# FP4 block quantisation chain rewritten around exponent-bit rounding, with its scratch buffers in the weight and FFN phases

A Trainium2 kernel in raw Bass for eight cores, reviewed for correctness before it was run.

## The reference

~~~python
import numpy as np
import jax
import jax.numpy as jnp
def _softmax(x, axis=-1):
    return jax.nn.softmax(x, axis=axis)
def _gelu(x):
    return jax.nn.gelu(x, approximate=True)
def _silu(x):
    return jax.nn.silu(x)
def _sigmoid(x):
    return jax.nn.sigmoid(x)
def _layernorm(x, axis=-1, eps=1e-5):
    m = jnp.mean(x, axis=axis, keepdims=True)
    v = jnp.var(x, axis=axis, keepdims=True)
    return (x - m) / jnp.sqrt(v + eps)
def _scatter_add(tgt, idx, src, axis=0):
    return tgt.at[idx].add(src)
def _segment_sum(src, seg, n):
    return jax.ops.segment_sum(src, seg, n)
kernel_name = 'mk_seq_preln_d1_jaxref_1024_ca9e1a'
def setup_inputs(seed: int = 0):
    np.random.seed(seed)
    _w = jnp.asarray
    def _L0_attn_setup():
        import jax, jax.numpy as jnp
        import numpy as np
        B, S, D = (2, 2048, 1024)
        H, L = (16, 64)
        ROPE_BASE = 10000.0
        def _rope_tables(seq_len, dim):
            inv_freq = 1.0 / ROPE_BASE ** (2.0 * jnp.arange(0, dim // 2, dtype=jnp.float32) / dim)
            pos = jnp.arange(seq_len, dtype=jnp.float32)
            ang = pos[:, None] * inv_freq[None, :]
            cos = jnp.cos(ang).reshape(1, seq_len, 1, dim // 2)
            sin = jnp.sin(ang).reshape(1, seq_len, 1, dim // 2)
            return (cos, sin)
        def _apply_rope(t, cos, sin):
            tr = t.reshape(*t.shape[:-1], -1, 2)
            x0, x1 = (tr[..., 0], tr[..., 1])
            out = jnp.concatenate([x0 * cos - x1 * sin, x0 * sin + x1 * cos], axis=-1)
            return out.reshape(t.shape)
        key = jax.random.key(seed)
        ks = jax.random.split(key, 5)
        scale = 0.03
        return {'x': jax.random.normal(ks[0], (B, S, D), dtype=jnp.float32), 'Wq': jax.random.normal(ks[1], (D, H * L), dtype=jnp.float32) * scale, 'bq': jnp.zeros((H * L,), dtype=jnp.float32), 'Wk': jax.random.normal(ks[2], (D, H * L), dtype=jnp.float32) * scale, 'bk': jnp.zeros((H * L,), dtype=jnp.float32), 'Wv': jax.random.normal(ks[3], (D, H * L), dtype=jnp.float32) * scale, 'bv': jnp.zeros((H * L,), dtype=jnp.float32), 'Wo': jax.random.normal(ks[4], (H * L, D), dtype=jnp.float32) * scale, 'bo': jnp.zeros((D,), dtype=jnp.float32)}
    _L0_attn_in = _L0_attn_setup()
    def _L0_ffn_setup():
        import jax, jax.numpy as jnp
        import numpy as np
        BLOCK = 16
        _GRID = jnp.array([0.0, 0.5, 1.0, 1.5, 2.0, 3.0, 4.0, 6.0], dtype=jnp.float32)
        _MID = jnp.array([0.25, 0.75, 1.25, 1.75, 2.5, 3.5, 5.0], dtype=jnp.float32)
        def fp4_quant_dequant(x):
            shape = x.shape
            xb = x.reshape(shape[:-1] + (shape[-1] // BLOCK, BLOCK))
            scale = jnp.max(jnp.abs(xb), axis=-1, keepdims=True) / 6.0
            scale = jnp.maximum(scale, jnp.float32(1e-12))
            xn = xb / scale
            idx = jnp.searchsorted(_MID, jnp.abs(xn))
            q = _GRID[idx] * jnp.sign(xn) * scale
            return q.reshape(shape)
        def fp4_linear(x, w):
            xq = fp4_quant_dequant(x)
            wq = fp4_quant_dequant(w)
            return jnp.einsum('bsk,nk->bsn', xq, wq)
        key = jax.random.key(seed)
        k1, k2, k3, k4 = jax.random.split(key, 4)
        H, I = (1024, 2816)
        x = jax.random.normal(k1, (4, 4096, H), dtype=jnp.float32)
        w_gate = jax.random.normal(k2, (I, H), dtype=jnp.float32) * 0.02
        w_up = jax.random.normal(k3, (I, H), dtype=jnp.float32) * 0.02
        w_down = jax.random.normal(k4, (H, I), dtype=jnp.float32) * 0.02
        return {'x': x, 'w_gate': w_gate, 'w_up': w_up, 'w_down': w_down}
    _L0_ffn_in = _L0_ffn_setup()
    _d = {
        "L0_attn_x": _L0_attn_in["x"],
        "L0_attn_Wq": _L0_attn_in["Wq"],
        "L0_attn_bq": _L0_attn_in["bq"],
        "L0_attn_Wk": _L0_attn_in["Wk"],
        "L0_attn_bk": _L0_attn_in["bk"],
        "L0_attn_Wv": _L0_attn_in["Wv"],
        "L0_attn_bv": _L0_attn_in["bv"],
        "L0_attn_Wo": _L0_attn_in["Wo"],
        "L0_attn_bo": _L0_attn_in["bo"],
        "L0_ffn_w_gate": _L0_ffn_in["w_gate"],
        "L0_ffn_w_up": _L0_ffn_in["w_up"],
        "L0_ffn_w_down": _L0_ffn_in["w_down"],
    }
    _x0 = _d["L0_attn_x"]
    _d["L0_attn_x"] = jax.random.normal(jax.random.fold_in(jax.random.key(seed), 1), (8, 2048, 1024), dtype=_x0.dtype)
    del _x0
    return _d
def reference(L0_attn_x, L0_attn_Wq, L0_attn_bq, L0_attn_Wk, L0_attn_bk, L0_attn_Wv, L0_attn_bv, L0_attn_Wo, L0_attn_bo, L0_ffn_w_gate, L0_ffn_w_up, L0_ffn_w_down):
    def _L0_attn_ref(x, Wq, bq, Wk, bk, Wv, bv, Wo, bo):
        import jax, jax.numpy as jnp
        import numpy as np
        B, S, D = (2, 2048, 1024)
        H, L = (16, 64)
        ROPE_BASE = 10000.0
        def _rope_tables(seq_len, dim):
            inv_freq = 1.0 / ROPE_BASE ** (2.0 * jnp.arange(0, dim // 2, dtype=jnp.float32) / dim)
            pos = jnp.arange(seq_len, dtype=jnp.float32)
            ang = pos[:, None] * inv_freq[None, :]
            cos = jnp.cos(ang).reshape(1, seq_len, 1, dim // 2)
            sin = jnp.sin(ang).reshape(1, seq_len, 1, dim // 2)
            return (cos, sin)
        def _apply_rope(t, cos, sin):
            tr = t.reshape(*t.shape[:-1], -1, 2)
            x0, x1 = (tr[..., 0], tr[..., 1])
            out = jnp.concatenate([x0 * cos - x1 * sin, x0 * sin + x1 * cos], axis=-1)
            return out.reshape(t.shape)
        b, s, _ = x.shape
        q = (x @ Wq + bq).reshape(b, s, H, L)
        k = (x @ Wk + bk).reshape(b, s, H, L)
        v = (x @ Wv + bv).reshape(b, s, H, L)
        cos, sin = _rope_tables(s, L)
        q = _apply_rope(q, cos, sin)
        k = _apply_rope(k, cos, sin)
        q = jnp.transpose(q, (0, 2, 1, 3))
        k = jnp.transpose(k, (0, 2, 1, 3))
        v = jnp.transpose(v, (0, 2, 1, 3))
        scores = jnp.einsum('bnqd,bnkd->bnqk', q, k) / jnp.sqrt(jnp.float32(L))
        causal = jnp.arange(s)[None, :] <= jnp.arange(s)[:, None]
        scores = jnp.where(causal, scores, -1000000000.0)
        attn = jax.nn.softmax(scores, axis=-1)
        attended = jnp.einsum('bnqk,bnkd->bnqd', attn, v)
        attended = jnp.transpose(attended, (0, 2, 1, 3)).reshape(b, s, H * L)
        return attended @ Wo + bo
    def _L0_ffn_ref(x, w_gate, w_up, w_down):
        import jax, jax.numpy as jnp
        import numpy as np
        BLOCK = 16
        _GRID = jnp.array([0.0, 0.5, 1.0, 1.5, 2.0, 3.0, 4.0, 6.0], dtype=jnp.float32)
        _MID = jnp.array([0.25, 0.75, 1.25, 1.75, 2.5, 3.5, 5.0], dtype=jnp.float32)
        def fp4_quant_dequant(x):
            shape = x.shape
            xb = x.reshape(shape[:-1] + (shape[-1] // BLOCK, BLOCK))
            scale = jnp.max(jnp.abs(xb), axis=-1, keepdims=True) / 6.0
            scale = jnp.maximum(scale, jnp.float32(1e-12))
            xn = xb / scale
            idx = jnp.searchsorted(_MID, jnp.abs(xn))
            q = _GRID[idx] * jnp.sign(xn) * scale
            return q.reshape(shape)
        def fp4_linear(x, w):
            xq = fp4_quant_dequant(x)
            wq = fp4_quant_dequant(w)
            return jnp.einsum('bsk,nk->bsn', xq, wq)
        gate = fp4_linear(x, w_gate)
        y = fp4_linear(x, w_up)
        h = jax.nn.silu(gate) * y
        return fp4_linear(h, w_down)
    x = L0_attn_x
    x = x + _L0_attn_ref(_layernorm(x, axis=-1), L0_attn_Wq, L0_attn_bq, L0_attn_Wk, L0_attn_bk, L0_attn_Wv, L0_attn_bv, L0_attn_Wo, L0_attn_bo)
    x = x + _L0_ffn_ref(_layernorm(x, axis=-1), L0_ffn_w_gate, L0_ffn_w_up, L0_ffn_w_down)
    return x
~~~

## The kernel before

This version passed the check below.

Parts that the change does not touch are left out, as marked.

~~~python
import numpy as np
import ml_dtypes
import concourse.bass as bass
import concourse.mybir as mybir
from concourse.bass_utils import run_bass_kernel_spmd
from contextlib import ExitStack
F32 = mybir.dt.float32
BF16 = mybir.dt.bfloat16
Alu = mybir.AluOpType
AFT = mybir.ActivationFunctionType
AX = mybir.AxisListType
S, D, H = 2048, 1024, 16
NT = S // 128
KC = D // 128
NP = H // 2
DFF = 2816
NJ = DFF // 128
TH = [1.0, 3.0, 5.0, 7.0, 10.0, 14.0, 20.0]
class Sem:
    def __init__(self, handle):
        self.h = handle
        self.n = 0
class Sched:
    ENGS = ("sync", "tensor", "scalar", "vector", "gpsimd")
    def __init__(self):
        self.steps = {e: [] for e in self.ENGS}
    def add(self, eng, emit, waits=(), inc=None, inc_amt=1):
        self.steps[eng].append((list(waits), emit, inc, inc_amt))
        if inc is not None:
            inc.n += inc_amt
            return inc.n
        return None
    def run(self, block):
        for eng in self.ENGS:
            steps = self.steps[eng]
            if not steps:
                continue
            def mk(steps):
                def f(ctx):
# ... lines 40 to 48 left out
def build_nc(debug=False):
    nc = bass.Bass("TRN2", target_bir_lowering=False)
    x_h = nc.dram_tensor("x", [S, D], F32, kind="ExternalInput").ap()
    wqkv_h = nc.dram_tensor("wqkv", [D, NP * 384], F32,
                            kind="ExternalInput").ap()
    wo_h = nc.dram_tensor("wo", [D, D], F32, kind="ExternalInput").ap()
    bqkv_h = nc.dram_tensor("bqkv", [1, NP * 384], F32,
                            kind="ExternalInput").ap()
    bo_h = nc.dram_tensor("bo", [1, D], F32, kind="ExternalInput").ap()
    wg_h = nc.dram_tensor("wg", [DFF, D], F32, kind="ExternalInput").ap()
    wu_h = nc.dram_tensor("wu", [DFF, D], F32, kind="ExternalInput").ap()
    wd_h = nc.dram_tensor("wd", [D, DFF], F32, kind="ExternalInput").ap()
    cos_h = nc.dram_tensor("cosv", [S, 32], F32, kind="ExternalInput").ap()
    sin_h = nc.dram_tensor("sinv", [S, 32], F32, kind="ExternalInput").ap()
    idn_h = nc.dram_tensor("idn", [128, 128], F32, kind="ExternalInput").ap()
    msk_h = nc.dram_tensor("msk", [128, 4 * 512], F32, kind="ExternalInput").ap()
    out_h = nc.dram_tensor("out", [S, D], F32, kind="ExternalOutput").ap()
    xscr = nc.dram_tensor("xscr", [S, D], F32, kind="Internal").ap()
    wgq_raw = nc.dram_tensor("wgq_raw", [DFF, D], BF16, kind="Internal").ap()
    wuq_raw = nc.dram_tensor("wuq_raw", [DFF, D], BF16, kind="Internal").ap()
    wdq_raw = nc.dram_tensor("wdq_raw", [D, DFF], BF16, kind="Internal").ap()
# ... lines 70 to 73 left out
    def mksb(st, name, shape, dtype=F32, side=None):
        kw = {"side": side} if side else {}
        return st.enter_context(nc.sbuf_tensor(name, shape, dtype, **kw))
    R = "right"
    sDMA = Sem(root.enter_context(nc.semaphore("sDMA")))
    sSCR = Sem(root.enter_context(nc.semaphore("sSCR")))
    sCST = Sem(root.enter_context(nc.semaphore("sCST")))
    sBIA = Sem(root.enter_context(nc.semaphore("sBIA")))
    sWB = Sem(root.enter_context(nc.semaphore("sWB")))
    sWO = Sem(root.enter_context(nc.semaphore("sWO")))
    sXA = [Sem(root.enter_context(nc.semaphore(f"sXA{i}"))) for i in range(2)]
    sXC = [Sem(root.enter_context(nc.semaphore(f"sXC{i}"))) for i in range(2)]
    sXF = [Sem(root.enter_context(nc.semaphore(f"sXF{i}"))) for i in range(2)]
    sWE = [Sem(root.enter_context(nc.semaphore(f"sWE{i}"))) for i in range(2)]
    sEO = [Sem(root.enter_context(nc.semaphore(f"sEO{i}"))) for i in range(2)]
    sDP = [Sem(root.enter_context(nc.semaphore(f"sDP{i}"))) for i in range(2)]
    sEB = [Sem(root.enter_context(nc.semaphore(f"sEB{i}"))) for i in range(2)]
    sFO = [Sem(root.enter_context(nc.semaphore(f"sFO{i}"))) for i in range(2)]
    sPE = Sem(root.enter_context(nc.semaphore("sPE")))
    sACT = Sem(root.enter_context(nc.semaphore("sACT")))
    sDVE = Sem(root.enter_context(nc.semaphore("sDVE")))
    psA = root.enter_context(nc.psum_tensor("psA", [128, 512], F32))
    psB = root.enter_context(nc.psum_tensor("psB", [128, 512], F32))
    psC = root.enter_context(nc.psum_tensor("psC", [128, 512], F32))
    psD = root.enter_context(nc.psum_tensor("psD", [128, 512], F32))
    psO = root.enter_context(nc.psum_tensor("psO", [128, 1024], F32))
    psT1 = root.enter_context(nc.psum_tensor("psT1", [128, 1024], BF16))
    psT2 = root.enter_context(nc.psum_tensor("psT2", [128, 1024], BF16))
    psTs = [psT1, psT2]
    idn = mksb(root, "idn_b", [128, 128], BF16)
    ones1 = mksb(root, "ones1", [1, 128], BF16)
    epsc = mksb(root, "epsc", [128, 1], F32)
    nb12 = mksb(root, "nb12", [128, 1], F32)
    rstd_all = mksb(root, "rstd_all", [128, NT], F32)
    negm_all = mksb(root, "negm_all", [128, NT], F32)
    sch = Sched()
    def dma(eng, sem, out, in_, waits=()):
        def emit(ctx, out=out, in_=in_):
            return ctx.dma_start(out=out, in_=in_)
        return sch.add(eng, emit, waits=waits, inc=sem, inc_amt=16)
    dbg_outs = []
    def dbg(name, shape, dtype, src_ap, waits):
        if not debug:
            return
        hap = nc.dram_tensor(name, shape, dtype, kind="ExternalOutput").ap()
        dbg_outs.append(name)
        dma("gpsimd", sSCR, hap, src_ap, waits=list(waits))
    def quant_chain(bufs, F, src, soff, dst, doff, waits1, waits3):
        (qu, qt_, qa, qb_, qc_, sg, s2, bm, sh, rb, bmc, rb2, xsq) = bufs
        nb = F // 16
        def c1r(v):
            sv = src.ap()[:, soff:soff + F].rearrange(
                "p (b k) -> p b k", k=16)
            return v.tensor_reduce(bm[:, 0:nb], sv, AX.X, Alu.max,
                                   apply_absolute_value=True)
        v1r = sch.add("vector", c1r, waits=list(waits1), inc=sDVE)
        aq = sch.add("scalar", (lambda c: c.activation(
            xsq[:, 0:F], src.ap()[:, soff:soff + F], AFT.Abs)),
            waits=list(waits1), inc=sACT)
        def c1(v):
            v.tensor_scalar(bmc[:, 0:nb], bm[:, 0:nb], 6e-12, None,
                            Alu.max)
            v.tensor_scalar(sh[:, 0:nb], bm[:, 0:nb], 6e-12, 1.0 / 12.0,
                            Alu.max, Alu.mult)
            return v.tensor_scalar(sg[:, 0:F], src.ap()[:, soff:soff + F],
                                   0.0, None, Alu.is_ge)
        v1a = sch.add("vector", c1, waits=[(sDVE, v1r)], inc=sDVE)
        v1 = sch.add("vector", (lambda v: v.reciprocal(
            rb[:, 0:nb], bmc[:, 0:nb])), waits=[(sDVE, v1a)], inc=sDVE)
        v1b = sch.add("vector", (lambda v: v.tensor_scalar(
            rb2[:, 0:nb], rb[:, 0:nb], 24.0, None, Alu.mult)),
            waits=[(sDVE, v1)], inc=sDVE)
        def c2(v):
            rbb = rb2.ap()[:, 0:nb].unsqueeze(2).broadcast_to(
                [128, nb, 16])
            return v.tensor_tensor(
                qu.ap()[:, 0:F].rearrange("p (b k) -> p b k", k=16),
                xsq.ap()[:, 0:F].rearrange("p (b k) -> p b k", k=16),
                rbb, Alu.mult)
        v2 = sch.add("vector", c2, waits=[(sDVE, v1b), (sACT, aq)],
                     inc=sDVE)
        def c3a(v):
            u = qu.ap()[:, 0:F]
            v.tensor_scalar(qa[:, 0:F], u, TH[0], None, Alu.is_gt)
            v.tensor_scalar(qc_[:, 0:F], u, TH[4], None, Alu.is_gt)
            return v.tensor_scalar(s2[:, 0:F], sg[:, 0:F], 2.0, -1.0,
                                   Alu.mult, Alu.add)
        va = sch.add("vector", c3a, waits=[(sDVE, v2)] + list(waits3),
                     inc=sDVE)
        def c3b(v):
            u = qu.ap()[:, 0:F]
            v.scalar_tensor_tensor(qb_[:, 0:F], u, TH[1], qa.ap()[:, 0:F],
                                   Alu.is_gt, Alu.add)
            return v.scalar_tensor_tensor(qt_[:, 0:F], u, TH[5],
                                          qc_.ap()[:, 0:F],
                                          Alu.is_gt, Alu.add)
        vb = sch.add("vector", c3b, waits=[(sDVE, va)], inc=sDVE)
        def c3c(v):
            u = qu.ap()[:, 0:F]
            v.scalar_tensor_tensor(qa[:, 0:F], u, TH[2], qb_.ap()[:, 0:F],
                                   Alu.is_gt, Alu.add)
            return v.scalar_tensor_tensor(qc_[:, 0:F], u, TH[6],
                                          qt_.ap()[:, 0:F],
                                          Alu.is_gt, Alu.add)
        vc = sch.add("vector", c3c, waits=[(sDVE, vb)], inc=sDVE)
        def c3d(v):
            u = qu.ap()[:, 0:F]
            v.scalar_tensor_tensor(qb_[:, 0:F], u, TH[3], qa.ap()[:, 0:F],
                                   Alu.is_gt, Alu.add)
            return v.scalar_tensor_tensor(qt_[:, 0:F], u, TH[6],
                                          qc_.ap()[:, 0:F],
                                          Alu.is_gt, Alu.add)
        vd = sch.add("vector", c3d, waits=[(sDVE, vc)], inc=sDVE)
        ve = sch.add("vector", (lambda v: v.scalar_tensor_tensor(
            qa[:, 0:F], qt_.ap()[:, 0:F], 2.0, qb_.ap()[:, 0:F],
            Alu.mult, Alu.add)), waits=[(sDVE, vd)], inc=sDVE)
        def c3f(v):
            F2 = F // 2
            nb2 = nb // 2
            v.tensor_tensor(
                qc_.ap()[:, 0:F2].rearrange("p (b k) -> p b k", k=16),
                qa.ap()[:, 0:F2].rearrange("p (b k) -> p b k", k=16),
                sh.ap()[:, 0:nb2].unsqueeze(2).broadcast_to([128, nb2, 16]),
                Alu.mult)
            return v.tensor_tensor(
                qb_.ap()[:, 0:F2].rearrange("p (b k) -> p b k", k=16),
                qa.ap()[:, F2:F].rearrange("p (b k) -> p b k", k=16),
                sh.ap()[:, nb2:nb].unsqueeze(2).broadcast_to([128, nb2, 16]),
                Alu.mult)
        vf = sch.add("vector", c3f, waits=[(sDVE, ve)], inc=sDVE)
        def c3g(v):
            F2 = F // 2
            v.tensor_tensor(dst.ap()[:, doff:doff + F2],
                            qc_.ap()[:, 0:F2], s2.ap()[:, 0:F2], Alu.mult)
            return v.tensor_tensor(dst.ap()[:, doff + F2:doff + F],
                                   qb_.ap()[:, 0:F2],
                                   s2.ap()[:, F2:F], Alu.mult)
        return sch.add("vector", c3g, waits=[(sDVE, vf)], inc=sDVE)
    with root, nc.Block() as block:
        stTmp = ExitStack()
        idn_f = mksb(stTmp, "idn_f", [128, 128], F32, side=R)
        cos_f = mksb(stTmp, "cos_f", [128, NT, 32], F32, side=R)
        sin_f = mksb(stTmp, "sin_f", [128, NT, 32], F32, side=R)
        msk_f = mksb(stTmp, "msk_f", [128, 4, 512], F32, side=R)
        bst = mksb(stTmp, "bst", [1, NP * 384], F32, side=R)
        stCst = ExitStack()
        cosb = mksb(stCst, "cosb", [128, NT, 32], BF16)
        sinb = mksb(stCst, "sinb", [128, NT, 32], BF16)
        mskb = mksb(stCst, "mskb", [128, 4, 512], BF16)
        bqkvs = mksb(stCst, "bqkvs", [1, NP * 384], BF16)
        bos = mksb(stCst, "bos", [1, D], BF16)
        dma("sync", sCST, cos_f[:], cos_h.rearrange("(n p) j -> p n j", p=128))
        dma("sync", sCST, sin_f[:], sin_h.rearrange("(n p) j -> p n j", p=128))
        dma("sync", sCST, idn_f[:], idn_h)
        w_pre = dma("sync", sCST, msk_f[:],
                    msk_h.rearrange("p (m f) -> p m f", f=512))
        def cast_consts(v):
            v.memset(epsc[:], 1e-5)
            v.memset(nb12[:], -12.0)
# ... lines 233 to 265 left out
        for t in range(NT):
# ... lines 267 to 271 left out
            vsumA[t] = sch.add("vector", (lambda v, r=r: v.reduce_sum(
                mv[r][:, 0:1], x_a[r][:], AX.X)),
                waits=[(sXA[r], wxd)], inc=sDVE)
            asq = sch.add("scalar", (lambda c, r=r: c.activation(
                sqt[:], x_a[r][:], AFT.Square, accum_out=mv[r][:, 1:2])),
                waits=[(sXA[r], wxd)], inc=sACT)
            def stat2(v, r=r):
                v.tensor_scalar(mvb[r][:, 0:1], mv[r][:, 0:1], 1.0 / D, None,
                                Alu.mult)
                return v.tensor_scalar(mvb[r][:, 1:2], mv[r][:, 1:2],
                                       1.0 / D, 1e-5, Alu.mult, Alu.add)
            v2a = sch.add("vector", stat2,
                          waits=[(sACT, asq), (sDVE, vsumA[t])], inc=sDVE)
            v2b = sch.add("vector", (lambda v, r=r: v.tensor_tensor(
                mvb[r][:, 2:3], mvb[r][:, 0:1], mvb[r][:, 0:1], Alu.mult)),
                waits=[(sDVE, v2a)], inc=sDVE)
            vst = sch.add("vector", (lambda v, r=r: v.tensor_tensor(
                mvb[r][:, 3:4], mvb[r][:, 1:2], mvb[r][:, 2:3],
                Alu.subtract)),
                waits=[(sDVE, v2b)], inc=sDVE)
            vrc = sch.add("vector", (lambda v, r=r: v.reciprocal(
                rinv1[r][:], mvb[r][:, 3:4])), waits=[(sDVE, vst)],
                inc=sDVE)
            ast = sch.add("scalar", (lambda c, r=r: c.activation(
                rstd1[r][:], rinv1[r][:], AFT.Sqrt)),
                waits=[(sDVE, vrc)], inc=sACT)
            vng = sch.add("vector", (lambda v, r=r: v.tensor_scalar(
                negm1[r][:], mvb[r][:, 0:1], rstd1[r].ap(), -1.0,
                Alu.mult, Alu.mult)),
                waits=[(sACT, ast)], inc=sDVE)
            aapA[t] = sch.add("scalar", (lambda c, r=r: c.activation(
                xl1[r][:], x_a[r][:], AFT.Identity,
                bias=negm1[r].ap(), scale=rstd1[r].ap())),
                waits=[(sDVE, vng)], inc=sACT)
            def trsA(te, r=r):
                ins = None
                for j in range(KC):
                    ins = te.transpose(psTs[r][:, j * 128:(j + 1) * 128],
                                       xl1[r][:, j * 128:(j + 1) * 128],
                                       idn[:])
                return ins
            wtr = [(sACT, aapA[t]), (sDVE, v_consts)]
            if t >= 2:
                wtr.append((sACT, evacA[t - 2]))
            ptr = sch.add("tensor", trsA, waits=wtr, inc=sPE)
            evacA[t] = sch.add("scalar", (lambda c, t=t, r=r: c.copy(
                xlT.ap()[:, :, t * 128:(t + 1) * 128],
                psTs[r].ap().rearrange("p (j f) -> p j f", f=128))),
                waits=[(sPE, ptr)], inc=sACT)
        phaseA_act = sACT.n
        sch.run(block)
        stLN.close()
        stEq = ExitStack()
        FQ = 1024
        wfE = [mksb(stEq, f"wfE{i}", [128, FQ], F32, side=R) for i in range(2)]
        quE = mksb(stEq, "quE", [128, FQ], F32, side=R)
        qtE = mksb(stEq, "qtE", [128, FQ], F32, side=R)
        qcA = mksb(stEq, "qcA", [128, FQ], F32, side=R)
        qcB = mksb(stEq, "qcB", [128, FQ], F32, side=R)
        qcC = mksb(stEq, "qcC", [128, FQ], F32, side=R)
        qsg = mksb(stEq, "qsg", [128, FQ], BF16, side=R)
        qs2 = mksb(stEq, "qs2", [128, FQ], BF16, side=R)
        qqE = [mksb(stEq, f"qqE{i}", [128, FQ], BF16, side=R)
               for i in range(2)]
        qbm = mksb(stEq, "qbm", [128, FQ // 16], F32, side=R)
        qsh = mksb(stEq, "qsh", [128, FQ // 16], F32, side=R)
        qrb = mksb(stEq, "qrb", [128, FQ // 16], F32, side=R)
        qbc = mksb(stEq, "qbc", [128, FQ // 16], F32, side=R)
        qr2 = mksb(stEq, "qr2", [128, FQ // 16], F32, side=R)
        qxs = mksb(stEq, "qxs", [128, FQ], F32, side=R)
        bufsE = (quE, qtE, qcA, qcB, qcC, qsg, qs2, qbm, qsh, qrb, qbc,
                 qr2, qxs)
        wjobs = []
        for rt in range(NJ):
            wjobs.append((wg_h, wgq_raw, rt, 0, 1024))
        for rt in range(NJ):
            wjobs.append((wu_h, wuq_raw, rt, 0, 1024))
        for rt in range(KC):
            for cc, F in ((0, 1024), (1024, 1024), (2048, 768)):
                wjobs.append((wd_h, wdq_raw, rt, cc, F))
        e1 = {"ji": 0, "stage2": None, "prev_chain": 0, "out_dma": {},
              "aq_prev": {}}
        a_done_dve = sDVE.n
        def e1_stage1():
            ji = e1["ji"]
            if ji >= len(wjobs):
                return
            wh, raw, rt, cc, F = wjobs[ji]
            r = ji % 2
            ws = ([(sDVE, e1["prev_chain"])] if ji >= 1
                  else [(sACT, phaseA_act), (sDVE, a_done_dve)])
            wdma = dma("sync", sWE[r], wfE[r][:, 0:F],
                       wh[rt * 128:(rt + 1) * 128, cc:cc + F], waits=ws)
            e1["stage2"] = (ji, wh, raw, rt, cc, F, r, wdma)
            e1["ji"] = ji + 1
        def e1_do_stage2():
# ... lines 368 to 373 left out
            if ji >= 2 and (ji - 2) in e1["out_dma"]:
                w3.append((sEO[qr], e1["out_dma"][ji - 2]))
            qv = quant_chain(bufsE, F, wfE[r], 0, qqE[qr], 0,
                             [(sWE[r], wdma)], w3)
            e1["prev_chain"] = qv
# ... lines 379 to 396 left out
        PT = mksb(stB, "PT", [128, 4, 512], BF16, side=R)
# ... lines 398 to 414 left out
        for pr in range(NP):
# ... lines 416 to 425 left out
            for t in range(NT):
                ps = [psA, psB][t % 2]
                def qkv(te, t=t, ps=ps, pr=pr):
# ... lines 429 to 433 left out
                    return te.matmul(ps[:, 0:384], ones1.ap(),
                                     bqkvs.ap()[:, pr * 384:(pr + 1) * 384],
                                     start=False, stop=True)
                waits = [(sDVE, wcast_done), (sACT, bias_cast_done),
                         (sACT, phaseA_act)]
# ... lines 439 to 453 left out
            def rope2a(v):
                cb = cosb.ap().unsqueeze(2).broadcast_to([128, NT, 2, 32])
                sbb = sinb.ap().unsqueeze(2).broadcast_to([128, NT, 2, 32])
                qv = q_tok.ap().rearrange("p n (h x j) -> p n h x j",
                                          h=2, x=2, j=32)
# ... lines 459 to 461 left out
                kx0, kx1 = kv[:, :, :, 0, :], kv[:, :, :, 1, :]
                v.tensor_tensor(tR[0][:], qx0, cb, Alu.mult)
                v.tensor_tensor(tR[1][:], qx1, sbb, Alu.mult)
                v.tensor_tensor(tR[2][:], qx0, sbb, Alu.mult)
                v.tensor_tensor(tR[3][:], qx1, cb, Alu.mult)
                v.tensor_tensor(tR[4][:], kx0, cb, Alu.mult)
                v.tensor_tensor(tR[5][:], kx1, sbb, Alu.mult)
                v.tensor_tensor(tR[6][:], kx0, sbb, Alu.mult)
                return v.tensor_tensor(tR[7][:], kx1, cb, Alu.mult)
            wsr = [(sACT, qkv_evac)]
            if pr > 0:
                wsr.append((sDVE, vr_prev))
            vra = sch.add("vector", rope2a, waits=wsr, inc=sDVE)
            def rope2b(v):
# ... lines 476 to 479 left out
                v.tensor_tensor(qv[:, :, :, 0, :], tR[0].ap(), tR[1].ap(),
                                Alu.subtract)
                v.tensor_tensor(qv[:, :, :, 1, :], tR[2].ap(), tR[3].ap(),
                                Alu.add)
                v.tensor_tensor(kv[:, :, :, 0, :], tR[4].ap(), tR[5].ap(),
                                Alu.subtract)
                return v.tensor_tensor(kv[:, :, :, 1, :], tR[6].ap(),
                                       tR[7].ap(), Alu.add)
# ... lines 488 to 490 left out
            tr_evac = {}
            for which, src, dstT, vw in (("q", q_tok, QTr, vr_q),
                                         ("k", k_tok, KTr, vr_k)):
                for g in range(2):
                    ps = psTs[g % 2]
                    def trs(te, src=src, g=g, ps=ps):
                        ins = None
                        for jj in range(8):
                            t = g * 8 + jj
                            ins = te.transpose(ps[:, jj * 128:(jj + 1) * 128],
                                               src[:, t, :], idn[:])
                        return ins
                    waits = [(sDVE, vw)]
# ... lines 504 to 509 left out
                    if tr_evac:
                        waits.append((sACT, max(tr_evac.values())))
                    ptr = sch.add("tensor", trs, waits=waits, inc=sPE)
                    tr_evac[(which, g)] = sch.add("scalar", (
# ... lines 514 to 517 left out
            for hh in range(2):
                po = 64 * hh
                for qb in range(4):
# ... lines 521 to 525 left out
                    for kc in range(nkc):
                        bk = sc_ctr % 2
                        sc_ctr += 1
                        def smm(te, kc=kc, qb=qb, po=po, ps=sc_banks[bk]):
                            return te.matmul(
                                ps[:],
                                KTr.ap()[po:po + 64, kc * 128:(kc + 1) * 128],
                                QTr.ap()[po:po + 64, qb * 512:(qb + 1) * 512],
                                start=True, stop=True)
                        waits = [(sACT, trq_done)]
                        if sc_last_exp[bk]:
# ... lines 537 to 539 left out
                        if len(pend) >= 2:
# ... lines 541 to 544 left out
                            exp_of[kcp] = sch.add("scalar", (
                                lambda c, kcp=kcp, ps=sc_banks[bkp]:
                                c.activation(
                                    PT[:, kcp % 4, :], ps[:], AFT.Exp,
                                    bias=nb12.ap(), scale=0.125)),
                                waits=ew, inc=sACT)
# ... lines 551 to 553 left out
                            if mneed:
                                vmk = sch.add("vector", (
                                    lambda v, kcp=kcp, qb=qb: v.tensor_tensor(
                                        PT[:, kcp % 4, :], PT[:, kcp % 4, :],
                                        mskb.ap()[:, kcp - 4 * qb, :],
                                        Alu.mult)),
                                    waits=[(sACT, exp_of[kcp])], inc=sDVE)
                            def avm(te, kcp=kcp, hh=hh, nkc=nkc, abk=abk):
# ... lines 562 to 637 left out
                vnorm = sch.add("vector", (lambda v: v.tensor_tensor(
                    attokn[:], attok.ap()[:, :, 0:64],
                    rd16.ap().unsqueeze(2).broadcast_to([128, NT, 64]),
                    Alu.mult)), waits=[(sDVE, vrd)], inc=sDVE)
                for g in range(2):
                    def t2s(te, g=g):
# ... lines 644 to 691 left out
        for t in range(NT):
# ... lines 693 to 698 left out
            def omm(te, t=t, ob0=ob0, ob1=ob1):
                ins = None
                for nh, ob in ((0, ob0), (1, ob1)):
# ... lines 702 to 706 left out
                    ins = te.matmul(ob, ones1.ap(),
                                    bos.ap()[:, nh * 512:(nh + 1) * 512],
                                    start=False, stop=True)
                return ins
            waits = [(sACT, stB_attn_done), (sDVE, wo_cast)]
# ... lines 712 to 725 left out
            vsum = sch.add("vector", (lambda v, r=r: v.reduce_sum(
                mv2[r][:, 0:1], x1b[r][:], AX.X)),
                waits=[(sDVE, epiC[t])], inc=sDVE)
            asq = sch.add("scalar", (lambda c, r=r: c.activation(
                sqt2[:], x1b[r][:], AFT.Square, accum_out=mv2[r][:, 1:2])),
                waits=[(sDVE, epiC[t])], inc=sACT)
            def stat2d(v, t=t, r=r):
                v.tensor_scalar(mvb2[r][:, 0:1], mv2[r][:, 0:1], 1.0 / D,
                                None, Alu.mult)
                v.tensor_scalar(negm_all[:, t:t + 1], mv2[r][:, 0:1],
                                -1.0 / D, None, Alu.mult)
                return v.tensor_scalar(mvb2[r][:, 1:2], mv2[r][:, 1:2],
                                       1.0 / D, 1e-5, Alu.mult, Alu.add)
            v2a = sch.add("vector", stat2d, waits=[(sACT, asq), (sDVE, vsum)],
                          inc=sDVE)
            v2b = sch.add("vector", (lambda v, r=r: v.tensor_tensor(
                mvb2[r][:, 2:3], mvb2[r][:, 0:1], mvb2[r][:, 0:1],
                Alu.mult)),
                waits=[(sDVE, v2a)], inc=sDVE)
            vst = sch.add("vector", (lambda v, r=r: v.tensor_tensor(
                rt2[r][:, 0:1], mvb2[r][:, 1:2], mvb2[r][:, 2:3],
                Alu.subtract)), waits=[(sDVE, v2b)], inc=sDVE)
            vC[t] = sch.add("vector", (lambda v, r=r: v.reciprocal(
                rt2[r][:, 1:2], rt2[r][:, 0:1])), waits=[(sDVE, vst)],
                inc=sDVE)
            aC[t] = sch.add("scalar", (lambda c, t=t, r=r: c.activation(
                rstd_all[:, t:t + 1], rt2[r][:, 1:2], AFT.Sqrt)),
                waits=[(sDVE, vC[t])], inc=sACT)
            e1_pump()
# ... lines 755 to 765 left out
        stC.close()
        stEq.close()
        stXlT.close()
        stAttnT.close()
# ... lines 770 to 835 left out
        stEc.close()
        stF = ExitStack()
        x_t = [mksb(stF, f"x_t{i}", [128, D], F32, side=R) for i in range(2)]
        xl2c = mksb(stF, "xl2c", [128, D], F32, side=R)
        xqb = mksb(stF, "xqb", [128, D], BF16, side=R)
        xqT_t = mksb(stF, "xqT_t", [128, KC, 128], BF16, side=R)
        silu_sb = [mksb(stF, f"silu{i}", [128, 512], F32, side=R)
                   for i in range(2)]
        up_sb = [mksb(stF, f"up{i}", [128, 512], F32, side=R)
                 for i in range(2)]
        hmat = [mksb(stF, f"hmat{i}", [128, 512], F32, side=R)
                for i in range(2)]
        hqb = [mksb(stF, f"hqb{i}", [128, 512], BF16, side=R)
               for i in range(2)]
        hqT_t = mksb(stF, "hqT_t", [128, NJ, 128], BF16, side=R)
        outb = [mksb(stF, f"outb{i}", [128, D], F32, side=R) for i in range(2)]
        FQ2 = 512
        bufsF = []
        for i in range(2):
            bufsF.append((
                mksb(stF, f"quF{i}", [128, FQ2], F32, side=R),
                mksb(stF, f"qtF{i}", [128, FQ2], F32, side=R),
                mksb(stF, f"qcAF{i}", [128, FQ2], F32, side=R),
                mksb(stF, f"qcBF{i}", [128, FQ2], F32, side=R),
                mksb(stF, f"qcCF{i}", [128, FQ2], F32, side=R),
                mksb(stF, f"qsgF{i}", [128, FQ2], BF16, side=R),
                mksb(stF, f"qs2F{i}", [128, FQ2], BF16, side=R),
                mksb(stF, f"qbmF{i}", [128, FQ2 // 16], F32, side=R),
                mksb(stF, f"qshF{i}", [128, FQ2 // 16], F32, side=R),
                mksb(stF, f"qrbF{i}", [128, FQ2 // 16], F32, side=R),
                mksb(stF, f"qbcF{i}", [128, FQ2 // 16], F32, side=R),
                mksb(stF, f"qr2F{i}", [128, FQ2 // 16], F32, side=R),
                mksb(stF, f"qxsF{i}", [128, FQ2], F32, side=R),
            ))
        ncl = [(0, 512), (512, 512), (1024, 512), (1536, 512), (2048, 512),
               (2560, 256)]
        g_banks = [psA, psC]
        u_banks = [psB, psD]
        g_last = [0, 0]
        u_last = [0, 0]
        chain_last_tr = {}
        prev_down = 0
        prev_epi = 0
        out_dma = {}
        gi = 0
        for t in range(NT):
            r = t % 2
            wx = [(sDP[0], xdump_done[0]), (sDP[1], xdump_done[1])]
            if t < 2:
                wx += [(sDVE, wq_done_vec), (sACT, wq_done_act),
                       (sPE, wq_done_pe)]
            if t >= 2:
                wx.append((sDVE, prev_epi))
            wxd = dma("sync", sXF[r], x_t[r][:], xscr_v[:, t, :], waits=wx)
            ac = sch.add("scalar", (lambda c, t=t, r=r: c.activation(
                xl2c[:], x_t[r][:], AFT.Identity,
                bias=negm_all.ap()[:, t:t + 1], scale=1.0)),
                waits=[(sXF[r], wxd), (sACT, wq_done_act),
# ... lines 894 to 914 left out
            def plan_tail(ncc, nsz, cset):
# ... lines 916 to 934 left out
                def dmm(te, ncc=ncc, njj=njj):
                    ins = None
                    for jj in range(njj):
                        j = ncc // 128 + jj
                        for nh in range(2):
                            ins = te.matmul(
# ... lines 941 to 943 left out
                                start=(j == 0), stop=(j == NJ - 1),
                                skip_group_check=True)
                    return ins
                wd_ = [(sACT, ehq)]
# ... lines 948 to 951 left out
            for nci, (ncc, nsz) in enumerate(ncl):
# ... lines 953 to 976 left out
                asl = sch.add("scalar", (lambda c, t=t, nsz=nsz, gb=gb,
                                         cset=cset: c.activation(
                    silu_sb[cset][:, 0:nsz], gb[:, 0:nsz], AFT.Silu,
                    scale=rstd_all.ap()[:, t:t + 1])),
                    waits=[(sPE, pg)], inc=sACT)
                g_last[cset] = asl
                aup = sch.add("scalar", (lambda c, t=t, nsz=nsz, ub=ub,
                                         cset=cset: c.activation(
                    up_sb[cset][:, 0:nsz], ub[:, 0:nsz], AFT.Identity,
                    scale=rstd_all.ap()[:, t:t + 1])),
                    waits=[(sPE, pu)], inc=sACT)
                u_last[cset] = aup
                vh = sch.add("vector", (lambda v, nsz=nsz, cset=cset:
                             v.tensor_tensor(
                    hmat[cset][:, 0:nsz], silu_sb[cset][:, 0:nsz],
                    up_sb[cset][:, 0:nsz], Alu.mult)),
                    waits=[(sACT, asl), (sACT, aup)], inc=sDVE)
                w3h = ([(sPE, chain_last_tr[cset])]
# ... lines 995 to 1015 left out
        sch.run(block)
        stF.close()
        stE.close()
        nc._dbg_outs = dbg_outs
    return nc
_NC_CACHE = {}
# ... lines 1022 to 1025 left out
def _rope_tables():
    j = np.arange(32, dtype=np.float32)
    inv = (np.float32(1.0) /
           np.float32(10000.0) ** (np.float32(2.0) * j / np.float32(64.0)))
    pos = np.arange(S, dtype=np.float32)
    ang = (pos[:, None] * inv[None, :]).astype(np.float32)
    return (np.cos(ang).astype(np.float32), np.sin(ang).astype(np.float32))
def _perm():
    p = np.zeros(D, dtype=np.int64)
    for h in range(H):
        for j in range(32):
# ... lines 1037 to 1039 left out
def _masks():
    out = np.zeros((128, 4, 512), dtype=np.float32)
    kt = np.arange(128)[:, None]
    qt = np.arange(512)[None, :]
    for m in range(4):
        out[:, m, :] = (qt >= m * 128 + kt).astype(np.float32)
    return out.reshape(128, 4 * 512)
def kernel(L0_attn_x, L0_attn_Wq, L0_attn_bq, L0_attn_Wk, L0_attn_bk,
           L0_attn_Wv, L0_attn_bv, L0_attn_Wo, L0_attn_bo,
           L0_ffn_w_gate, L0_ffn_w_up, L0_ffn_w_down):
    x = np.ascontiguousarray(np.asarray(L0_attn_x, dtype=np.float32))
    perm = _perm()
    wq = np.asarray(L0_attn_Wq, dtype=np.float32)[:, perm]
    wk = np.asarray(L0_attn_Wk, dtype=np.float32)[:, perm]
    bq = np.asarray(L0_attn_bq, dtype=np.float32)[perm]
    bk = np.asarray(L0_attn_bk, dtype=np.float32)[perm]
    wv = np.asarray(L0_attn_Wv, dtype=np.float32)
    bv = np.asarray(L0_attn_bv, dtype=np.float32)
    wqkv = np.empty((D, NP * 384), dtype=np.float32)
    bqkv = np.empty((1, NP * 384), dtype=np.float32)
    for pr in range(NP):
        cs = slice(pr * 128, (pr + 1) * 128)
# ... lines 1062 to 1066 left out
        bqkv[0, pr * 384 + 256:pr * 384 + 384] = bv[cs]
    wo = np.ascontiguousarray(np.asarray(L0_attn_Wo, dtype=np.float32))
    bo = np.asarray(L0_attn_bo, dtype=np.float32).reshape(1, D).copy()
    wg = np.ascontiguousarray(np.asarray(L0_ffn_w_gate, dtype=np.float32))
    wu = np.ascontiguousarray(np.asarray(L0_ffn_w_up, dtype=np.float32))
    wd = np.ascontiguousarray(np.asarray(L0_ffn_w_down, dtype=np.float32))
    cosv, sinv = _rope_tables()
    idn = np.eye(128, dtype=np.float32)
    msk = _masks()
    nc = _get_nc()
    in_maps = []
    for b in range(8):
        in_maps.append({
            "x": np.ascontiguousarray(x[b]),
            "wqkv": wqkv, "wo": wo, "bqkv": bqkv, "bo": bo,
            "wg": wg, "wu": wu, "wd": wd,
            "cosv": cosv, "sinv": sinv, "idn": idn, "msk": msk,
        })
    res = run_bass_kernel_spmd(nc, in_maps, core_ids=list(range(8)))
    return np.stack([np.asarray(r["out"], dtype=np.float32)
                     for r in res.results], axis=0)
~~~

## The change

The change replaces the seven-threshold comparison ladder, sign mask and ScalarE `Abs` pass of `quant_chain` with a short VectorE-only chain. Each element is scaled to xn·2^-64, and a rounding addend is derived from its own exponent bits with one AND/OR instruction. Adding and subtracting that addend rounds to step 0.5, 1 or 2, which is the FP4 grid. The scratch tuple shrinks from 13 buffers to 9 in both the weight phase and the FFN phase, which saves VectorE work and SBUF.

~~~diff
--- before.py
+++ after.py
@@ -14,9 +14,12 @@
 KC = D // 128
 NP = H // 2
 DFF = 2816
 NJ = DFF // 128
-TH = [1.0, 3.0, 5.0, 7.0, 10.0, 14.0, 20.0]
+I32 = mybir.dt.int32
+UNIT = float(np.float32(6.0 * (1.0 - 2.0 ** -21) * 2.0 ** -64))
+MAGIC = 1.5 * 2.0 ** (22 - 64)
+NEG_SCALE = -float(np.float32(2.0 ** 64 / 6.0))
 class Sem:
     def __init__(self, handle):
         self.h = handle
         self.n = 0
@@ -118,98 +121,45 @@
         hap = nc.dram_tensor(name, shape, dtype, kind="ExternalOutput").ap()
         dbg_outs.append(name)
         dma("gpsimd", sSCR, hap, src_ap, waits=list(waits))
     def quant_chain(bufs, F, src, soff, dst, doff, waits1, waits3):
-        (qu, qt_, qa, qb_, qc_, sg, s2, bm, sh, rb, bmc, rb2, xsq) = bufs
+        (qu, qy, qt_, qm, bm, nsh, rb, bmc, rb2) = bufs
         nb = F // 16
-        def c1r(v):
-            sv = src.ap()[:, soff:soff + F].rearrange(
-                "p (b k) -> p b k", k=16)
-            return v.tensor_reduce(bm[:, 0:nb], sv, AX.X, Alu.max,
-                                   apply_absolute_value=True)
-        v1r = sch.add("vector", c1r, waits=list(waits1), inc=sDVE)
-        aq = sch.add("scalar", (lambda c: c.activation(
-            xsq[:, 0:F], src.ap()[:, soff:soff + F], AFT.Abs)),
-            waits=list(waits1), inc=sACT)
-        def c1(v):
-            v.tensor_scalar(bmc[:, 0:nb], bm[:, 0:nb], 6e-12, None,
-                            Alu.max)
-            v.tensor_scalar(sh[:, 0:nb], bm[:, 0:nb], 6e-12, 1.0 / 12.0,
-                            Alu.max, Alu.mult)
-            return v.tensor_scalar(sg[:, 0:F], src.ap()[:, soff:soff + F],
-                                   0.0, None, Alu.is_ge)
-        v1a = sch.add("vector", c1, waits=[(sDVE, v1r)], inc=sDVE)
-        v1 = sch.add("vector", (lambda v: v.reciprocal(
-            rb[:, 0:nb], bmc[:, 0:nb])), waits=[(sDVE, v1a)], inc=sDVE)
-        v1b = sch.add("vector", (lambda v: v.tensor_scalar(
-            rb2[:, 0:nb], rb[:, 0:nb], 24.0, None, Alu.mult)),
+        def blk(ap):
+            return ap.rearrange("p (b k) -> p b k", k=16)
+        def bcast(tile):
+            return tile.ap()[:, 0:nb].unsqueeze(2).broadcast_to([128, nb, 16])
+        v1 = sch.add("vector", (lambda v: v.tensor_reduce(
+            bm[:, 0:nb], blk(src.ap()[:, soff:soff + F]), AX.X, Alu.max,
+            apply_absolute_value=True)), waits=list(waits1), inc=sDVE)
+        v2 = sch.add("vector", (lambda v: v.tensor_scalar(
+            bmc[:, 0:nb], bm[:, 0:nb], 6e-12, None, Alu.max)),
             waits=[(sDVE, v1)], inc=sDVE)
-        def c2(v):
-            rbb = rb2.ap()[:, 0:nb].unsqueeze(2).broadcast_to(
-                [128, nb, 16])
-            return v.tensor_tensor(
-                qu.ap()[:, 0:F].rearrange("p (b k) -> p b k", k=16),
-                xsq.ap()[:, 0:F].rearrange("p (b k) -> p b k", k=16),
-                rbb, Alu.mult)
-        v2 = sch.add("vector", c2, waits=[(sDVE, v1b), (sACT, aq)],
-                     inc=sDVE)
-        def c3a(v):
-            u = qu.ap()[:, 0:F]
-            v.tensor_scalar(qa[:, 0:F], u, TH[0], None, Alu.is_gt)
-            v.tensor_scalar(qc_[:, 0:F], u, TH[4], None, Alu.is_gt)
-            return v.tensor_scalar(s2[:, 0:F], sg[:, 0:F], 2.0, -1.0,
-                                   Alu.mult, Alu.add)
-        va = sch.add("vector", c3a, waits=[(sDVE, v2)] + list(waits3),
-                     inc=sDVE)
-        def c3b(v):
-            u = qu.ap()[:, 0:F]
-            v.scalar_tensor_tensor(qb_[:, 0:F], u, TH[1], qa.ap()[:, 0:F],
-                                   Alu.is_gt, Alu.add)
-            return v.scalar_tensor_tensor(qt_[:, 0:F], u, TH[5],
-                                          qc_.ap()[:, 0:F],
-                                          Alu.is_gt, Alu.add)
-        vb = sch.add("vector", c3b, waits=[(sDVE, va)], inc=sDVE)
-        def c3c(v):
-            u = qu.ap()[:, 0:F]
-            v.scalar_tensor_tensor(qa[:, 0:F], u, TH[2], qb_.ap()[:, 0:F],
-                                   Alu.is_gt, Alu.add)
-            return v.scalar_tensor_tensor(qc_[:, 0:F], u, TH[6],
-                                          qt_.ap()[:, 0:F],
-                                          Alu.is_gt, Alu.add)
-        vc = sch.add("vector", c3c, waits=[(sDVE, vb)], inc=sDVE)
-        def c3d(v):
-            u = qu.ap()[:, 0:F]
-            v.scalar_tensor_tensor(qb_[:, 0:F], u, TH[3], qa.ap()[:, 0:F],
-                                   Alu.is_gt, Alu.add)
-            return v.scalar_tensor_tensor(qt_[:, 0:F], u, TH[6],
-                                          qc_.ap()[:, 0:F],
-                                          Alu.is_gt, Alu.add)
-        vd = sch.add("vector", c3d, waits=[(sDVE, vc)], inc=sDVE)
-        ve = sch.add("vector", (lambda v: v.scalar_tensor_tensor(
-            qa[:, 0:F], qt_.ap()[:, 0:F], 2.0, qb_.ap()[:, 0:F],
-            Alu.mult, Alu.add)), waits=[(sDVE, vd)], inc=sDVE)
-        def c3f(v):
-            F2 = F // 2
-            nb2 = nb // 2
-            v.tensor_tensor(
-                qc_.ap()[:, 0:F2].rearrange("p (b k) -> p b k", k=16),
-                qa.ap()[:, 0:F2].rearrange("p (b k) -> p b k", k=16),
-                sh.ap()[:, 0:nb2].unsqueeze(2).broadcast_to([128, nb2, 16]),
-                Alu.mult)
-            return v.tensor_tensor(
-                qb_.ap()[:, 0:F2].rearrange("p (b k) -> p b k", k=16),
-                qa.ap()[:, F2:F].rearrange("p (b k) -> p b k", k=16),
-                sh.ap()[:, nb2:nb].unsqueeze(2).broadcast_to([128, nb2, 16]),
-                Alu.mult)
-        vf = sch.add("vector", c3f, waits=[(sDVE, ve)], inc=sDVE)
-        def c3g(v):
-            F2 = F // 2
-            v.tensor_tensor(dst.ap()[:, doff:doff + F2],
-                            qc_.ap()[:, 0:F2], s2.ap()[:, 0:F2], Alu.mult)
-            return v.tensor_tensor(dst.ap()[:, doff + F2:doff + F],
-                                   qb_.ap()[:, 0:F2],
-                                   s2.ap()[:, F2:F], Alu.mult)
-        return sch.add("vector", c3g, waits=[(sDVE, vf)], inc=sDVE)
+        def recip(v):
+            v.tensor_scalar(nsh[:, 0:nb], bmc[:, 0:nb], NEG_SCALE, None,
+                            Alu.mult)
+            return v.reciprocal(rb[:, 0:nb], bmc[:, 0:nb])
+        v3 = sch.add("vector", recip, waits=[(sDVE, v2)], inc=sDVE)
+        v4 = sch.add("vector", (lambda v: v.tensor_scalar(
+            rb2[:, 0:nb], rb[:, 0:nb], UNIT, None, Alu.mult)),
+            waits=[(sDVE, v3)], inc=sDVE)
+        v5 = sch.add("vector", (lambda v: v.tensor_tensor(
+            blk(qu.ap()[:, 0:F]), blk(src.ap()[:, soff:soff + F]),
+            bcast(rb2), Alu.mult)), waits=[(sDVE, v4)], inc=sDVE)
+        v6 = sch.add("vector", (lambda v: v.tensor_scalar(
+            qy.ap()[:, 0:F].bitcast(I32), qu.ap()[:, 0:F].bitcast(I32),
+            0x7FFFFFFF, 22 << 23, Alu.bitwise_and, Alu.bitwise_or)),
+            waits=[(sDVE, v5)], inc=sDVE)
+        v7 = sch.add("vector", (lambda v: v.scalar_tensor_tensor(
+            qt_[:, 0:F], qy.ap()[:, 0:F], MAGIC, qu.ap()[:, 0:F],
+            Alu.max, Alu.add)), waits=[(sDVE, v6)], inc=sDVE)
+        v8 = sch.add("vector", (lambda v: v.scalar_tensor_tensor(
+            qm[:, 0:F], qy.ap()[:, 0:F], MAGIC, qt_.ap()[:, 0:F],
+            Alu.max, Alu.subtract)), waits=[(sDVE, v7)], inc=sDVE)
+        return sch.add("vector", (lambda v: v.tensor_tensor(
+            blk(dst.ap()[:, doff:doff + F]), blk(qm.ap()[:, 0:F]),
+            bcast(nsh), Alu.mult)), waits=[(sDVE, v8)] + list(waits3),
+            inc=sDVE)
     with root, nc.Block() as block:
         stTmp = ExitStack()
         idn_f = mksb(stTmp, "idn_f", [128, 128], F32, side=R)
         cos_f = mksb(stTmp, "cos_f", [128, NT, 32], F32, side=R)
@@ -324,24 +274,19 @@
         stEq = ExitStack()
         FQ = 1024
         wfE = [mksb(stEq, f"wfE{i}", [128, FQ], F32, side=R) for i in range(2)]
         quE = mksb(stEq, "quE", [128, FQ], F32, side=R)
+        qyE = mksb(stEq, "qyE", [128, FQ], F32, side=R)
         qtE = mksb(stEq, "qtE", [128, FQ], F32, side=R)
-        qcA = mksb(stEq, "qcA", [128, FQ], F32, side=R)
-        qcB = mksb(stEq, "qcB", [128, FQ], F32, side=R)
-        qcC = mksb(stEq, "qcC", [128, FQ], F32, side=R)
-        qsg = mksb(stEq, "qsg", [128, FQ], BF16, side=R)
-        qs2 = mksb(stEq, "qs2", [128, FQ], BF16, side=R)
+        qmE = mksb(stEq, "qmE", [128, FQ], F32, side=R)
         qqE = [mksb(stEq, f"qqE{i}", [128, FQ], BF16, side=R)
                for i in range(2)]
         qbm = mksb(stEq, "qbm", [128, FQ // 16], F32, side=R)
         qsh = mksb(stEq, "qsh", [128, FQ // 16], F32, side=R)
         qrb = mksb(stEq, "qrb", [128, FQ // 16], F32, side=R)
         qbc = mksb(stEq, "qbc", [128, FQ // 16], F32, side=R)
         qr2 = mksb(stEq, "qr2", [128, FQ // 16], F32, side=R)
-        qxs = mksb(stEq, "qxs", [128, FQ], F32, side=R)
-        bufsE = (quE, qtE, qcA, qcB, qcC, qsg, qs2, qbm, qsh, qrb, qbc,
-                 qr2, qxs)
+        bufsE = (quE, qyE, qtE, qmE, qbm, qsh, qrb, qbc, qr2)
         wjobs = []
         for rt in range(NJ):
             wjobs.append((wg_h, wgq_raw, rt, 0, 1024))
         for rt in range(NJ):
@@ -853,20 +798,16 @@
         bufsF = []
         for i in range(2):
             bufsF.append((
                 mksb(stF, f"quF{i}", [128, FQ2], F32, side=R),
+                mksb(stF, f"qyF{i}", [128, FQ2], F32, side=R),
                 mksb(stF, f"qtF{i}", [128, FQ2], F32, side=R),
-                mksb(stF, f"qcAF{i}", [128, FQ2], F32, side=R),
-                mksb(stF, f"qcBF{i}", [128, FQ2], F32, side=R),
-                mksb(stF, f"qcCF{i}", [128, FQ2], F32, side=R),
-                mksb(stF, f"qsgF{i}", [128, FQ2], BF16, side=R),
-                mksb(stF, f"qs2F{i}", [128, FQ2], BF16, side=R),
+                mksb(stF, f"qmF{i}", [128, FQ2], F32, side=R),
                 mksb(stF, f"qbmF{i}", [128, FQ2 // 16], F32, side=R),
                 mksb(stF, f"qshF{i}", [128, FQ2 // 16], F32, side=R),
                 mksb(stF, f"qrbF{i}", [128, FQ2 // 16], F32, side=R),
                 mksb(stF, f"qbcF{i}", [128, FQ2 // 16], F32, side=R),
                 mksb(stF, f"qr2F{i}", [128, FQ2 // 16], F32, side=R),
-                mksb(stF, f"qxsF{i}", [128, FQ2], F32, side=R),
             ))
         ncl = [(0, 512), (512, 512), (1024, 512), (1536, 512), (2048, 512),
                (2560, 256)]
         g_banks = [psA, psC]
~~~

## The check

The check is the build for the chip, then a run in the instruction-level simulator with its race detector on. The run must end, and the outputs must be finite and agree with the reference within bounds. The ways it can end:

A. it passes
B. a data race: two accesses to the same memory (SBUF, PSUM or DRAM) that nothing orders, a PSUM bank conflict among them
C. a semaphore race: a wait that different increments can meet, or an increment or clear that is not ordered with a wait and can change what the wait sees
D. deadlock or hang: instructions wait on each other for ever, whether the build finds the cycle, the simulator stops, or the run times out
E. NaN or inf turns up in an output or on the way
F. wrong values: finite, but they differ from the reference by more than the check allows
G. a read of memory that was never written or still holds another tile's data, or an access out of bounds
H. the build refuses the kernel: no space, an operand or instruction that the hardware rules do not allow, or a check of the builder such as low-precision accumulation
I. the chip stops the program with an error

## The review, before the run

**Numerics of the rounding.**
- `UNIT` is 6(1−2^-21)·2^-64, exact in fp32, so `qu` holds xn·2^-64 with |xn| < 6.
- The biased exponent is 65 for xn in [4,8), 64 for [2,4) and at most 63 below 2.
- OR with 22 (0b10110) gives 87, 86, and at most 63, because 63 already contains those bits.
- For [2,4), `qy` is m·2^-41 with ulp 2^-64, so the step is 1. For [4,8) the ulp is 2^-63, so the step is 2.
- Below 2, `Alu.max` selects `MAGIC` = 1.5·2^-42 with ulp 2^-65, so the step is 0.5. These are the grid and midpoints of the reference.
- The reference's left-sided `searchsorted` sends an exact tie down. The factor 1−2^-21 does the same and exceeds the few 2^-24 rounding errors of `rb`, `rb2` and `qu`.
- Binade crossing at y+u matters only within a few ulps of 2 or 4. An xn of exactly 4 becomes 4−2^-19, eight ulps below the edge, and t stays in the binade.
- Zero input gives y = 2^-105, then `MAGIC`, then 0.
- Sign: `qm` = max − t = −round(u), and `nsh` is negative, so the product is +q·bmc/6. The fp32 product is cast to bf16 as before.
- Range: bmc ≥ 6e-12 keeps `rb` near 1.7e11 at most, and `nsh` stays near 3e18·bmc. Nothing overflows.

**Operand rules.** Both ops of v6 are bitwise, and input and output are both int32 views of 4-byte tiles. The Trainium skill's page on DVE scalar operands says an immediate in bit-vector mode is a raw 32-bit pattern. 0x7FFFFFFF fits int32, but fp32 could not hold it; if the builder passed it as a float, the large-magnitude steps would be wrong. The remaining operand forms were already used in the old chain.

**Order inside a chain.** Each of v2 to v9 waits on its predecessor's `sDVE` value. `nsh` is written by the first, unsignalled instruction of `recip`. It is read only at v9, after v3's later increment from the same in-order engine.

**Reuse across chains.** v1 has only `waits1`, but it rewrites only `bm`, whose earlier reader v2 was confirmed by v3's wait. `nsh`, `qu`, `qy`, `qt` and `qm` are rewritten behind waits on higher `sDVE` counts. `waits3` moved to v9, the sole writer of `dst`, so the output DMA and PE readers stay protected.

**Source lifetime.** `src` is now read as late as v5. `wfE[r]` is refilled behind `prev_chain`, the end of a whole chain. `hmat` is rewritten by VectorE itself, behind v6's wait on v5, its last reader. `xl2c` is rewritten by ScalarE, and its PE path depends on the chain end.

**Ordering lost with `aq`.** The old ScalarE `Abs` waited on `vh`, so ScalarE saw that VectorE had read `silu_sb[cset]`. Now `asl` waits only `(sPE, pg)`. Two chunks later, `pg` follows the transposes of the earlier chunk on PE if `plan_tail` lags by one chunk. Those transposes need the chain end, so `vh` is ordered. The placement of `plan_tail` is not shown; `chain_last_tr[cset]` must exist before the second-next chain, which fits a lag of one. The same argument covers `up_sb`. In phase C, `mv2[r]` is protected because `asq` waits `epiC[t]`.

**Space and overlay.** `stEq` falls from about 41.25 KiB to 29.25 KiB per partition, and `bufsF` from about 29 to 17 KiB. Later right-side buffers move 12 KiB. The visible temporary set (`idn_f`, `cos_f`, `sin_f`, `msk_f`, `bst`) is 24.5 KiB and the layernorm buffers appear smaller. The moved phase B buffers should therefore not land on phase A memory. The first `wfE` load waits `phaseA_act` and `a_done_dve`.

**Semaphores.** All counts come from `sch.add`, so the removed `sACT` increments renumber themselves. No new cross-engine wait appears, so no cycle is added.

The least trusted place is the removed ScalarE wait behind `silu_sb` and `up_sb`, followed by the integer immediates of v6.

Chances: A 75%, B 8%, C 1%, D 1%, E 1%, F 7%, G 1%, H 5%, I 1%.

Forecast: A

## The result

The version passed the check. It also gave the right result on a Trainium2 chip.

## Why

**The rounding addend.** `UNIT` carries a factor 2^-64, so `qu` holds xn·(1−2^-21)·2^-64, a scaled magnitude under 6. Biased exponents are then 65 for [4,8), 64 for [2,4) and at most 63 below 2.

The OR with `22 << 23` gives 65|22 = 87 and 64|22 = 86, and leaves anything up to 63 at 63 or less. Exponent 86 puts the fp32 ulp at 2^-64, a step of 1. Exponent 87 gives a step of 2. Below 2, `Alu.max` picks `MAGIC`, 1.5·2^-42, whose ulp 2^-65 is a step of 0.5. These are the spacings of the reference's `_GRID`.

A bit more in the constant would break it. With `23 << 23`, 64|23 is 87, so [2,4) would round in steps of 2 and the value 3 could never appear. Not run.

**The sign.** `0x7FFFFFFF` clears the sign before the OR. Without it, `qy` would be negative for negative inputs and `Alu.max` would choose `MAGIC`, so large negatives would land on half steps such as −4.5. Not run. The signed input returns through `qu` in v7. v8 yields the negated rounded value, and the negative `nsh` turns it back.

**The bitwise immediates.** Both operands of v6 are `bitcast(I32)` views. The Trainium skill's page on DVE scalar operands says an immediate in bit-vector mode is a raw 32-bit pattern, which the mask needs. The passing run confirms that the mask and the OR constant acted as intended.

**Ties and edges.** `searchsorted` puts an exact midpoint in the lower cell. The factor 1−2^-21 lowers every magnitude by eight units of 2^-24, so midpoints fall down too.

Two edges stay inexact. A magnitude above a midpoint by less than about 2^-21 of itself falls down too, where the reference sends it up. The other edge is at 4. For a positive scaled value one to three ulps below 4, y+u crosses into the next binade and rounds there in steps of 2. One ulp and three ulps below 4 work out to 3 instead of 4; two ulps below gives 4. An xn of exactly 4 is shifted eight ulps down, and 8 − 4 leaves the sum inside the binade. The remaining window is about three ulps wide, and any such elements did not push the output out of bounds.

**Order inside the chain.** Each step from v2 on waits on the `sDVE` value of the step before, for example `waits=[(sDVE, v6)]` on v7. `nsh` is written by the unsignalled first instruction of `recip`. Its reader, v9, comes behind v4's wait on v3, whose increment follows that write on the same in-order engine.

**Reuse between chains.** v1 of the next chain rewrites only `bm`, whose reader v2 was confirmed by v3's wait. Every other scratch write waits on a count above the previous chain's last one.

`dst` now has a single writer, and `[(sDVE, v8)] + list(waits3)` guards it. If `waits3` had been dropped with the old `c3a`, `qqE` could have been overwritten while the output DMA two jobs earlier was still reading it. Not run.

**The removed ScalarE step.** The old `Abs` pass gave ScalarE a wait on `waits1`. Now `asl` shows only `waits=[(sPE, pg)]`, while `vh` on VectorE reads `silu_sb[cset]`. The race detector was on and the run passed, so another path orders the two. A likely one goes from the chain end through the `hqb` transposes and their evacuation on PE and ScalarE. The lines that would settle it are left out.

**Space.** `stEq` falls from 41.25 to 29.25 KiB per partition and `bufsF` from 29.25 to 17.25 KiB. The new addresses produced no conflict.

## On a chip

A simulator pass alone leaves open whether the silicon treats the integer immediates, the reciprocal's last bits and same-engine timing as modelled; the VectorE skill page says a VectorE read after write with no semaphore can be stale on trn2. Here the code puts an `sDVE` wait on each dependent step, and this version is reported to give the right result on a Trainium2 chip. How often it was run there is not shown.

## The review in hindsight

The forecast was right. The deciding step was working the exponents through with numbers: "OR with 22 (0b10110) gives 87, 86, and at most 63". That tied all three steps to the reference grid and closed the largest numerical risk. The review also followed `waits3` to its new place on the only writer of `dst`.

It named the lost ScalarE wait behind `silu_sb` as least trusted and argued an order through the PE transposes. The passing run agrees that the accesses are ordered, though the exact path is not visible in the printed lines.

One small gap is real. "Binade crossing at y+u matters only within a few ulps of 2 or 4" was closed only for an xn of exactly 4. Positive scaled values one or three ulps below 4 still round to 3, which the arithmetic shows before any run. Near 2 the crossing does no harm. Whatever elements it touched, the output stayed within the bounds.

## What to carry to other kernels

When a ladder of comparisons becomes a bit trick on the float exponent, list the biased exponent of every input range, apply the constant in binary, and read off the resulting ulp. Then test ties, zero, both signs and the edges where the sum changes binade. When a step on another engine is removed, list what its wait had ordered besides its own data, and find a remaining path for each. Check that guards on the output buffer moved along with its writer.
